# A change to a kernel

A Trainium2 kernel in raw Bass. Each change is traced through the code before it is run; then its result is given, and at the end why.

## The inputs

From the reference program:

~~~python
kernel_name = 'mk_sandwich_d1_jaxref_r8_6a41fa'
~~~

The reference program's inputs, by name, type and shape:

~~~text
L0_attn_x: float32 [16, 256, 128]
L0_attn_w_q: float32 [128, 128]
L0_attn_b_q: float32 [128]
L0_attn_w_k: float32 [128, 128]
L0_attn_b_k: float32 [128]
L0_attn_w_v: float32 [128, 128]
L0_attn_b_v: float32 [128]
L0_attn_w_o: float32 [128, 128]
L0_attn_b_o: float32 [128]
L0_ffn_gate_w: float32 [32, 128]
L0_ffn_e_bias: float32 [32]
L0_ffn_up_w: float32 [32, 64, 128]
L0_ffn_down_w: float32 [32, 128, 64]
L0_ffn_shared_up_w: float32 [256, 128]
L0_ffn_shared_down_w: float32 [128, 256]
~~~

## The kernel

This version passes the check below. Parts that the changes do not touch are left out, as marked.

~~~python
from contextlib import ExitStack
import numpy as np
import concourse.bass as bass
from concourse import mybir
F32 = mybir.dt.float32
BF16 = mybir.dt.bfloat16
I32 = mybir.dt.int32
ALU = mybir.AluOpType
ACT = mybir.ActivationFunctionType
AX = mybir.AxisListType
P = 128
NB, T, D = 16, 256, 128
H, DK = 16, 8
TH = T // P
NT = NB * TH
NBLK = H // 2
UB = NBLK // 2
NU = 2 * NB
SLOTS = 6
Q_PARTS = (0, 0, 0, 1, 1, 2)
K_PARTS = (0, 1, 2, 0, 1, 0)
QK_ROWS = SLOTS * DK
# ... lines 23 to 28 stand in the diff
ROUTED_SCALE = 2.5
SI = 256
TILE = 512
NTILE = NB * T // TILE
C4 = TILE // P
# ... lines 34 to 39 stand in the diff
LN_LINKS = 16
RT_LINKS = 38
# ... lines 42 to 48 left out
def block_kernel(nc, x, wq, wk, wv, wo, bq, bk, bv, bo, gate, ebias, up, shup, down, shdown,
                 ident_f, ident_b, sel, out):
    with ExitStack() as ctx:
        def sb(name, shape, dt=F32):
            return ctx.enter_context(nc.sbuf_tensor(name, shape, dt))
        def ps(name, shape):
            return ctx.enter_context(nc.psum_tensor(name, shape, F32))
        def sem(name):
            return ctx.enter_context(nc.semaphore(name))
        q_scratch = nc.dram_tensor("q_scratch", (NB, SLOTS, 4, DK, UB, T), BF16).ap()
        k_scratch = nc.dram_tensor("k_scratch", (NB, SLOTS, 4, DK, UB, T), BF16).ap()
        xbig = sb("xbig", [P, NT, D])
        ybig = sb("ybig", [P, NT, D])
        wq_sb, wk_sb = sb("wq_sb", [P, D]), sb("wk_sb", [P, D])
        wv_sb, wo_sb = sb("wv_sb", [P, D]), sb("wo_sb", [P, D])
        bqk_sb = sb("bqk_sb", [P, 2])
        bv_sb, bo_sb = sb("bv_sb", [P, TH, D]), sb("bo_sb", [P, TH, D])
        gate_sb = sb("gate_sb", [P, E])
# ... lines 67 to 69 left out
        idf, idb = sb("idf", [P, P]), sb("idb", [P, P], BF16)
        sel_sb = sb("sel_sb", [3 * E, RBLK, P], BF16)
        stats = sb("stats", [P, NT, 6])
        rs1, nm1 = sb("rs1", [P, NT]), sb("nm1", [P, NT])
# ... lines 74 to 78 left out
        xn = sb("xn", [P, TH, D])
        xnT = [sb(f"xnT{i}", [P, T]) for i in range(2)]
        q_parts, k_parts = sb("q_parts", [P, 3, T], BF16), sb("k_parts", [P, 3, T], BF16)
        q_rest, k_rest = sb("q_rest", [P, T]), sb("k_rest", [P, T])
        qp = [sb(f"qp{i}", [P, 2, UB, T], BF16) for i in range(RING)]
        kp = [sb(f"kp{i}", [P, UB, T], BF16) for i in range(RING)]
# ... lines 85 to 88 left out
        mT_sb = [sb(f"mT{i}", [2 * M_ROWS * UB, T], BF16) for i in range(2)]
        probs = [sb(f"probs{j}", [P, TH, 2, T]) for j in range(NBLK)]
        oT_sb = sb("oT_sb", [P, 4, T])
        o_rec = sb("o_rec", [P, TH, H])
        o_sb = sb("o_sb", [P, TH, D])
        onT = sb("onT", [P, T])
        yn = sb("yn", [P, C4, D])
        xn2 = sb("xn2", [P, C4, D])
        xT = [sb(f"xT{i}", [P, TILE]) for i in range(2)]
        e_sb = sb("e_sb", [P, C4, E])
        score, choice = sb("score", [P, C4, E]), sb("choice", [P, C4, E])
        pair_hi, pair_lo = sb("pair_hi", [P, C4 * GROUPS, 2]), sb("pair_lo", [P, C4 * GROUPS, 2])
        g_top, g_mid, g_low = (sb(f"g_{n}", [P, C4 * GROUPS]) for n in ("top", "mid", "low"))
        g_score = sb("g_score", [P, C4, GROUPS])
        top8 = sb("top8", [P, C4, 8])
        above, need = sb("above", [P, C4, E]), sb("need", [P, C4])
        tied = [sb(f"tied{i}", [P, C4, E // 2 + E]) for i in range(3)]
        picked_g, picked = sb("picked_g", [P, C4, GROUPS]), sb("picked", [P, C4, E])
        w_sum, comb, c_rest = sb("w_sum", [P, C4]), sb("comb", [P, C4, E]), sb("c_rest", [P, C4, E])
        c_parts = sb("c_parts", [P, C4, 3, E], BF16)
        cT = [sb(f"cT{i}", [3 * E, TILE], BF16) for i in range(2)]
        r_sb = [sb(f"r{i}", [P, TILE]) for i in range(2)]
        r2_sb = [sb(f"rr{i}", [P, TILE]) for i in range(2)]
        h_sb = [sb(f"h{i}", [P, TILE]) for i in range(HRING)]
        fT_sb = sb("fT_sb", [P, TILE])
# ... lines 114 to 126 stand in the diff
        wb_loaded = sem("wb_loaded")
        preset = sem("preset")
        ones_set = sem("ones_set")
        ln1_done = sem("ln1_done")
# ... lines 131 to 133 left out
        xnT_kept = sem("xnT_kept")
        qk_done = sem("qk_done")
        part1_done = sem("part1_done")
        rest_done = sem("rest_done")
# ... lines 138 to 140 left out
        packed = [sem(f"packed{i}") for i in range(RING)]
        v_done = sem("v_done")
        v_kept = sem("v_kept")
# ... lines 144 to 148 left out
        mT_kept = sem("mT_kept")
        m_packed = [sem(f"m_packed{i}") for i in range(RING)]
        s2_done = sem("s2_done")
        exp_done = sem("exp_done")
# ... lines 153 to 156 left out
        o_kept = sem("o_kept")
        onT_done = sem("onT_done")
        onT_kept = sem("onT_kept")
        y_done = sem("y_done")
        y_kept = sem("y_kept")
# ... lines 162 to 168 left out
        xT_kept = sem("xT_kept")
        logit_done = sem("logit_done")
        e_done = sem("e_done")
        cparts_done = sem("cparts_done")
        cT_done = sem("cT_done")
        cT_kept = sem("cT_kept")
# ... lines 175 to 191 left out
        def _(sp):
            xd = x.rearrange("(n p) d -> p n d", p=P)
            sp.dma_start(xbig[:, 0:4], xd[:, 0:4]).then_inc(xq_loaded[0], 16)
            sp.dma_start(wq_sb[:, :], wq).then_inc(wa_loaded, 16)
            sp.dma_start(wk_sb[:, :], wk).then_inc(wa_loaded, 16)
            sp.dma_start(idf[:, :], ident_f).then_inc(wa_loaded, 16)
            sp.dma_start(bqk_sb[:, 0:1], bq.unsqueeze(1)).then_inc(wa_loaded, 16)
            sp.dma_start(bqk_sb[:, 1:2], bk.unsqueeze(1)).then_inc(wa_loaded, 16)
            sp.dma_start(wv_sb[:, :], wv).then_inc(wa_loaded, 16)
            for th in range(TH):
                sp.dma_start(bv_sb[:, th], bv.unsqueeze(0).to_broadcast((P, D))).then_inc(wa_loaded, 16)
            sp.dma_start(xbig[:, 4:NT], xd[:, 4:NT]).then_inc(xq_loaded[1], 16)
            sp.dma_start(idb[:, :], ident_b).then_inc(wa_loaded, 16)
            sp.dma_start(wo_sb[:, :], wo).then_inc(wa_loaded, 16)
            for th in range(TH):
                sp.dma_start(bo_sb[:, th], bo.unsqueeze(0).to_broadcast((P, D))).then_inc(wa_loaded, 16)
            def write_parts(b):
                sp.wait_ge(part3_done, b + 1)
                for parts, which, scratch in ((q_parts, Q_PARTS, q_scratch), (k_parts, K_PARTS, k_scratch)):
                    s = 0
                    while s < SLOTS:
# ... lines 213 to 217 left out
                        src = (parts[:, which[s]:which[s] + n, :] if n > 1 and step
                               else parts[:, which[s]:which[s] + 1, :].to_broadcast((P, n, T)))
                        sp.dma_start(dst, src).then_inc(scratch_done[b % 2], 16)
                        s += n
            def load_unit(u):
# ... lines 223 to 229 stand in the diff
                        sp.dma_start(dst, scratch[b, :, 2 * half + hh].rearrange("s d j t -> s d (j t)")
                                     ).then_inc(packed[u % RING], 16)
            def load_max(u):
                sp.wait_ge(mT_kept, u + 1)
                for hh in range(2):
                    at, n = 2 * QK_ROWS + M_ROWS * hh, M_ROWS * UB
                    sp.dma_start(qp[u % RING][at:at + M_ROWS, hh], mT_sb[u % 2][n * hh:n * (hh + 1), :]
                                 ).then_inc(m_packed[u % RING], 16)
            sp.wait_ge(preset, 1)
            sp.wait_ge(ones_set, 1)
# ... lines 240 to 245 left out
            wb = [(gate_sb[:, :], gate), (up_sb[:, 0:RBLK], up), (up_sb[:, RBLK:FBLK], shup),
                  (down_sb[:, 0:RBLK], down), (down_sb[:, RBLK:FBLK], shdown), (sel_sb[:, :, :], sel)]
            wb += [(ebias_sb[:, c], ebias.unsqueeze(0).to_broadcast((P, E))) for c in range(C4)]
            assert len(wb) == N_WB
            for b in range(NB):
# ... lines 251 to 258 left out
                if b == 1:
                    for dst, src in wb:
                        sp.dma_start(dst, src).then_inc(wb_loaded, 16)
            od = out.rearrange("(n p) d -> p n d", p=P)
            for i in range(NTILE):
                sp.wait_ge(ot_done, i + 1)
                sp.dma_start(od[:, C4 * i:C4 * (i + 1)], ot[i % 2][:, :, :]).then_inc(stored[i % 2], 16)
            for par in range(2):
                sp.wait_ge(stored[par], 16 * (NTILE // 2))
        @block.gpsimd
        def _(pool):
            for i in range(RING):
                ins = nc.gpsimd.memset(qp[i][:, :, :, :].rearrange("p a b c -> p (a b c)").bitcast(F32), 0.0)
# ... lines 272 to 275 left out
            for i in range(2):
                nc.gpsimd.memset(vv[i][:, :, :, DK + 1:VC], 0.0)
                ins = nc.gpsimd.memset(vv[i][:, :, :, DK:DK + 1], 1.0)
            ins.then_inc(preset, 1)
            def split_max(u):
                pool.wait_ge(max_done, 2 * UB * (u + 1))
                if u >= 1:
                    pool.wait_ge(mT_done, u)
                link = Link(pool, mparts_link, 3 * u)
                m, zero = mneg[u % 2], m_zero[:, :, :, :]
                link(nc.gpsimd.tensor_tensor(m_parts[:, :, :, 0], m[:, :, :, :], zero, ALU.add))
                link(nc.gpsimd.tensor_tensor(m_rest[:, :, :, :], m[:, :, :, :], m_parts[:, :, :, 0], ALU.subtract))
                link(nc.gpsimd.tensor_tensor(m_parts[:, :, :, 1], m_rest[:, :, :, :], zero, ALU.add))
                nc.gpsimd.tensor_tensor(m_parts[:, :, :, 2], m_rest[:, :, :, :], m_parts[:, :, :, 1],
                                        ALU.subtract).then_inc(mparts_done, 1)
            for u in range(NU - 1):
                split_max(u)
            def residual1(i):
                pool.wait_ge(yn_done, i + 1)
                xi = xbig[:, C4 * i:C4 * (i + 1)]
                nc.gpsimd.tensor_tensor(xi, xi, yn[:, :, :], ALU.add).then_inc(x1_done, 1)
            def residual2(i):
                pool.wait_ge(fn_done, i + 1)
                if i >= 2:
                    pool.wait_ge(stored[i % 2], 16 * (i // 2))
                nc.gpsimd.tensor_tensor(ot[i % 2][:, :, :], xbig[:, C4 * i:C4 * (i + 1)], fn[:, :, :],
                                        ALU.add).then_inc(ot_done, 1)
            residual1(0)
            split_max(NU - 1)
            for i in range(NTILE):
                if i + 1 < NTILE:
                    residual1(i + 1)
                if i >= 1:
                    residual2(i - 1)
            residual2(NTILE - 1)
        @block.scalar
        def _(act):
            def normalise(out_, in_, rs, nm):
                return nc.scalar.activation(out_, in_, ACT.Identity, bias=nm, scale=rs)
# ... lines 315 to 321 stand in the diff
                    t = TH * b + th
                    ins = normalise(xn[:, th], xbig[:, t], rs1[:, t:t + 1], nm1[:, t:t + 1])
                ins.then_inc(xn_done, 1)
            def keep_xnT(b):
# ... lines 326 to 338 stand in the diff
                copy(q_parts[:, 1], q_rest[:, :])
                copy(k_parts[:, 1], k_rest[:, :]).then_inc(part2_done, 1)
            def keep_mT(u):
# ... lines 342 to 354 stand in the diff
                    act.wait_ge(o_done, TH * b)
                copy(oT_sb[:, 2 * half:2 * half + 2, :], pO[:, :, :]).then_inc(oT_kept, 1)
            def keep_onT(b):
# ... lines 358 to 364 stand in the diff
                    if i >= 1:
                        act.wait_ge(x1_done, i)
                for cc in (c, c + 1):
                    ins = normalise(yn[:, cc], ybig[:, C4 * i + cc], rs2[:, cc:cc + 1], nm2[:, cc:cc + 1])
                if c:
                    ins.then_inc(yn_done, 1)
            def norm_x1(i, c):
# ... lines 372 to 375 left out
                for cc in (c, c + 1):
                    ins = normalise(xn2[:, cc], xbig[:, C4 * i + cc], rs3[:, cc:cc + 1], nm3[:, cc:cc + 1])
                if c:
                    ins.then_inc(xn2_done, 1)
            def keep_xT(i):
# ... lines 381 to 397 stand in the diff
                nc.scalar.activation(r_sb[k % 2][:, :], pU[k % 2], ACT.Relu).then_inc(relu_done, 1)
                act.wait_ge(relu_done, n + 1)
# ... lines 400 to 407 left out
            def keep_fT(i):
# ... lines 409 to 411 left out
                copy(fT_sb[:, :], pF[i % 2]).then_inc(fT_kept, 1)
            def norm_f(i, c):
# ... lines 414 to 417 left out
                for cc in (c, c + 1):
                    ins = normalise(fn[:, cc], pN[:, D * cc:D * (cc + 1)], rs4[:, cc:cc + 1], nm4[:, cc:cc + 1])
                if c:
# ... lines 421 to 464 stand in the diff
                    relu_square(i, k)
                    if i == 0:
                        if k == 0:
                            keep_oT(NB - 1, 1)
                        if k == 4:
                            keep_onT(NB - 1)
                    if k == 2 and i >= 1:
                        keep_fT(i - 1)
                    if i + 1 < NTILE:
# ... lines 474 to 477 left out
                        if k == 9:
                            keep_xT(i + 1)
                        if k == 10:
                            exp_logits(i + 1)
# ... lines 482 to 489 left out
        def _(dve):
            def norm_stats(link, tiles, rs, nm, before_write=None):
                n = len(tiles)
                for c, src in enumerate(tiles):
                    ins = nc.vector.bn_stats(stats[:, c, :], src)
                link(ins)
                v, t, y0, m, d = (w[:, 0:n] for w in (nw_v, nw_t, nw_i, nw_m, nw_d))
                even, odd = stats[:, 0:n, 0:3], stats[:, 0:n, 3:6]
                nc.vector.tensor_tensor(d, even[:, :, 1], odd[:, :, 1], ALU.subtract)
                nc.vector.tensor_tensor(m, even[:, :, 1], odd[:, :, 1], ALU.add)
                link(nc.vector.tensor_tensor(v, even[:, :, 2], odd[:, :, 2], ALU.add))
                link(nc.vector.scalar_tensor_tensor(out=d, in0=d, scalar=0.25, in1=d, op0=ALU.mult, op1=ALU.mult))
                link(nc.vector.scalar_tensor_tensor(out=v, in0=v, scalar=1.0 / D, in1=d, op0=ALU.mult, op1=ALU.add))
                link(nc.vector.tensor_scalar(v, v, EPS, None, ALU.add))
                link(nc.vector.tensor_scalar(y0, v.bitcast(I32), 1, None, ALU.arith_shift_right))
                if before_write:
                    dve.wait_ge(*before_write)
                link(nc.vector.tensor_scalar(rs.bitcast(I32), y0, -1.0, float(RSQRT_MAGIC), ALU.mult, ALU.add))
                for _ in range(3):
                    link(nc.vector.tensor_tensor(t, rs, rs, ALU.mult))
                    link(nc.vector.scalar_tensor_tensor(out=t, in0=t, scalar=-0.5, in1=v, op0=ALU.mult, op1=ALU.mult))
                    link(nc.vector.scalar_tensor_tensor(out=rs, in0=t, scalar=1.5, in1=rs, op0=ALU.add, op1=ALU.mult))
                return nc.vector.scalar_tensor_tensor(out=nm, in0=m, scalar=-0.5, in1=rs,
                                                      op0=ALU.mult, op1=ALU.mult)
# ... lines 514 to 520 stand in the diff
            def part3(b):
                dve.wait_ge(part2_done, b + 1)
                nc.vector.tensor_tensor(q_parts[:, 2], q_rest[:, :], q_parts[:, 1], ALU.subtract)
                nc.vector.tensor_tensor(k_parts[:, 2], k_rest[:, :], k_parts[:, 1], ALU.subtract).then_inc(part3_done, 1)
            def keep_v(b):
                dve.wait_ge(v_done, b + 1)
# ... lines 527 to 533 stand in the diff
                if k == 0 and u >= 2:
                    dve.wait_ge(mparts_done, u - 1)
                for hh in range(2):
                    dve.wait_ge(s1_done, 2 * (UB * u + k) + hh + 1)
                    nc.vector.tensor_reduce(mneg[u % 2][:, :, hh, k], pS1[hh][:, :].rearrange("p (a s) -> p a s", a=TH),
# ... lines 539 to 545 stand in the diff
                    dve.wait_ge(onT_done, b)
                nc.vector.tensor_tensor(o_sb[:, th].rearrange("p (h d) -> p h d", h=H), o[:, :, 0:DK],
                                        o_rec[:, th].unsqueeze(2).to_broadcast((P, H, DK)),
                                        ALU.mult).then_inc(o_kept, 1)
# ... lines 550 to 556 stand in the diff
                dve.wait_ge(y_kept, 2 * (i + 1))
                norm_stats(link, [ybig[:, C4 * i + c] for c in range(C4)], rs2[:, :], nm2[:, :],
                           (yn_done, i) if i >= 1 else None).then_inc(ln2_done, 1)
                assert link.n == LN_LINKS
            def stats_x1(i):
                link = Link(dve, ln3_link, LN_LINKS * i)
                dve.wait_ge(x1_done, i + 1)
                norm_stats(link, [xbig[:, C4 * i + c] for c in range(C4)], rs3[:, :], nm3[:, :],
                           (xn2_done, i) if i >= 1 else None).then_inc(ln3_done, 1)
                assert link.n == LN_LINKS
            def stats_f(i):
                link = Link(dve, ln4_link, LN_LINKS * i)
                dve.wait_ge(f_done, i + 1)
                norm_stats(link, [pN[:, D * c:D * (c + 1)] for c in range(C4)], rs4[:, :], nm4[:, :],
                           (fn_done, i) if i >= 1 else None).then_inc(ln4_done, 1)
                assert link.n == LN_LINKS
            def pick(link, values, least, n, want, picked_):
                pad = E // 2
                ab = above[:, :, 0:n]
                flat = lambda i, s=0: tied[i][:, :, pad - s:pad - s + n]
                least = least.to_broadcast((P, C4, n))
# ... lines 578 to 589 left out
            def route_scores(link, i):
                dve.wait_ge(e_done, i + 1)
# ... lines 592 to 602 left out
            def route_groups(link):
                for c in range(C4):
                    ins = nc.vector.max(top8[:, c], g_score[:, c])
                link(ins)
                pick(link, g_score[:, :, :], top8[:, :, TOPG - 1:TOPG], GROUPS, TOPG, picked_g[:, :, :])
                g = choice[:, :, :].rearrange("p c (g m) -> p (c g) m", g=GROUPS)
                link(nc.vector.tensor_tensor(g, g, picked_g[:, :, :].rearrange("p c g -> p (c g)").unsqueeze(2)
                                             .to_broadcast((P, C4 * GROUPS, E // GROUPS)), ALU.mult))
            def route_experts(link):
                for c in range(C4):
                    ins = nc.vector.max(top8[:, c], choice[:, c])
                link(ins)
                pick(link, choice[:, :, :], top8[:, :, TOPK - 1:TOPK], E, TOPK, picked[:, :, :])
            def route_weights(link, i):
# ... lines 617 to 626 left out
                link(nc.vector.tensor_tensor(c_rest[:, :, :], comb[:, :, :], c_parts[:, :, 0], ALU.subtract))
                link(nc.vector.tensor_copy(c_parts[:, :, 1], c_rest[:, :, :]))
                nc.vector.tensor_tensor(c_parts[:, :, 2], c_rest[:, :, :], c_parts[:, :, 1],
                                        ALU.subtract).then_inc(cparts_done, 1)
                assert link.n == RT_LINKS, link.n
            def weigh(i, k):
# ... lines 633 to 637 left out
                nc.vector.tensor_tensor(h_sb[n % HRING][:, :], pC[k % 2], r2_sb[k % 2][:, :],
                                        ALU.mult).then_inc(h_done, 1)
            for i in range(RING):
                ins = nc.vector.memset(kp[i][2 * QK_ROWS:P, :, :], 1.0)
            ins.then_inc(ones_set, 1)
            link = Link(dve, ln1_link, 0)
            dve.wait_ge(xq_loaded[0], 16)
            norm_stats(link, [xbig[:, t] for t in range(4)], rs1[:, 0:4], nm1[:, 0:4]).then_inc(ln1_done, 1)
            dve.wait_ge(wa_loaded, 16 * N_WA)
            dve.wait_ge(preset, 2)
# ... lines 648 to 689 stand in the diff
                for k in range(RBLK):
                    weigh(i, k)
                    if i == 0:
                        if k in (2, 3):
                            norm_o(NB - 1, k - 2)
                        if k == 6:
                            keep_y(NB - 1)
                    if i + 1 < NTILE:
# ... lines 698 to 701 left out
                        if k == 10:
                            route_scores(rt, i + 1)
                        if k == 11:
                            route_groups(rt)
                        if k == 12:
                            route_experts(rt)
                        if k == 13:
                            route_weights(rt, i + 1)
# ... lines 710 to 713 left out
        def _(pe):
            mm, tr = nc.tensor.matmul, nc.tensor.transpose
# ... lines 716 to 731 stand in the diff
                slot, n = u % RING, 2 * (UB * u + k) + hh
                if k == 0 and hh == 0:
                    pe.wait_ge(packed[slot], 4 * 16 * (u // RING + 1))
                if n >= 2:
                    pe.wait_ge(max_done, n - 1)
                for th in range(TH):
                    ins = mm(pS1[hh][:, T * th:T * (th + 1)], qp[slot][0:2 * QK_ROWS, hh, k, P * th:P * (th + 1)],
                             kp[slot][0:2 * QK_ROWS, k, :], start=True, stop=True)
# ... lines 740 to 756 stand in the diff
                    pe.wait_ge(oT_kept, 2 * b + g // 2)
                for sh in range(TH):
                    for h in range(4):
                        ins = mm(pO[VC * h:VC * (h + 1), g % 2], vv[b % 2][:, sh, 4 * g + h, :],
                                 probs[2 * g + h // 2][:, sh, h % 2, :], start=sh == 0, stop=sh == TH - 1)
                ins.then_inc(pv_done, 1)
# ... lines 763 to 802 stand in the diff
                if n >= 2:
                    pe.wait_ge(relu_done, n - 1)
                mm(pU[k % 2], up_sb[:, k], xT[i % 2][:, :], start=True, stop=True).then_inc(up_done, 1)
            def spread_block(i, k):
                if k == 0:
                    pe.wait_ge(cT_kept, i + 1)
                if RBLK * i + k >= 2:
                    pe.wait_ge(h_done, RBLK * i + k - 1)
                mm(pC[k % 2], sel_sb[:, k], cT[i % 2][:, :], start=True, stop=True).then_inc(spread_done, 1)
            def down_block(n):
# ... lines 813 to 819 left out
                mm(pF[i % 2], down_sb[:, k], h_sb[n % HRING][:, :], start=k == 0,
                   stop=k == FBLK - 1).then_inc(down_done, 1)
            def transpose_f(i):
                pe.wait_ge(fT_kept, i + 1)
                if i >= 1:
                    pe.wait_ge(fn_done, i)
                for c in range(C4):
# ... lines 827 to 915 stand in the diff
                    up_block(i, k)
# ... lines 917 to 920 left out
                    if i == 0:
# ... lines 922 to 928 stand in the diff
                        if k == 6:
                            project_y(NB - 1)
                        if k == 8:
                            pe.wait_ge(y_kept, NB)
                    elif k == 4:
# ... lines 934 to 988 left out
~~~

## The check

Each version is built for the chip and then run in the instruction-level simulator with its race detector on. The run must end, and the outputs must be finite and agree with the reference within bounds. A version can fail by a data race, a semaphore race, a deadlock, NaN or inf, wrong values, a read of memory that it has not written, or a refusal by the build. The simulator fills memory that was never written with NaN and refuses most reads of bytes that still belong to an earlier tile.

## Change 1, to the kernel above

~~~diff
--- before.py
+++ after.py
@@ -23,6 +23,7 @@
 M_ROWS = 3
 DIFF_ROWS = 2 * QK_ROWS + 2 * M_ROWS
 RING = 4
+S2_RING = 3
 SCALE = float(DK) ** -0.5
 VC = 32
 E, EI, GROUPS, TOPG, TOPK = 32, 64, 8, 4, 6
@@ -34,6 +35,7 @@
 RBLK = E * EI // P
 FBLK = RBLK + SI // P
 HRING = 3
+AHEAD = 3
 LAG = 2
 EPS = 1e-5
 RSQRT_MAGIC = 0x5F3759DF
@@ -114,13 +116,13 @@
         fn = sb("fn", [P, C4, D])
         ot = [sb(f"ot{i}", [P, C4, D]) for i in range(2)]
         pS1 = [ps(f"pS1_{i}", [P, TILE]) for i in range(2)]
-        pS2 = [ps(f"pS2_{i}", [P, TH, 2, T]) for i in range(2)]
+        pS2 = [ps(f"pS2_{i}", [P, 2, T]) for i in range(S2_RING)]
         pO = ps("pO", [P, 2, T])
-        pM = ps("pM", [P, TILE])
-        pMb = pM[:, :].bitcast(BF16)
+        pX, pY = ps("pX", [P, TILE]), ps("pY", [P, TILE])
+        pXb = pX[:, :].bitcast(BF16)
         pU = [pS1[i][:, :] for i in range(2)]
-        pC = [pS2[0][:, i].rearrange("p a b -> p (a b)") for i in range(2)]
-        pF = [pS2[1][:, i].rearrange("p a b -> p (a b)") for i in range(2)]
+        pC = [pS2[i][:, :, :].rearrange("p a b -> p (a b)") for i in range(2)]
+        pF = [pS2[2][:, :, :].rearrange("p a b -> p (a b)"), pY[:, :]]
         pN = pO[:, :, :].rearrange("p a b -> p (a b)")
         xq_loaded = [sem(f"xq_loaded{i}") for i in range(2)]
         wa_loaded = sem("wa_loaded")
@@ -223,7 +225,7 @@
                 b, half = divmod(u, 2)
                 sp.wait_ge(scratch_done[b % 2], N_PARTS * (b // 2 + 1))
                 if u >= RING:
-                    sp.wait_ge(s2_done, UB * (u - RING + 1))
+                    sp.wait_ge(s2_done, TH * UB * (u - RING + 1))
                 for hh in range(2):
                     rows = slice(QK_ROWS * hh, QK_ROWS * (hh + 1))
                     for dst, scratch in ((qp[u % RING][rows, hh], q_scratch), (kp[u % RING][rows], k_scratch)):
@@ -315,7 +317,7 @@
             def copy(out_, in_):
                 return nc.scalar.activation(out_, in_, ACT.Copy)
             def norm_x(b):
-                act.wait_ge(ln1_done, 1 if b < 2 else 2)
+                act.wait_ge(ln1_done, 1 if b < 2 else 2 if b < AHEAD else 3)
                 if b >= 1:
                     act.wait_ge(xnT_done, b)
                 for th in range(TH):
@@ -326,13 +328,13 @@
                 act.wait_ge(xnT_done, b + 1)
                 if b >= 2:
                     act.wait_ge(v_done, b - 1)
-                copy(xnT[b % 2][:, :], pM[:, 0:T]).then_inc(xnT_kept, 1)
+                copy(xnT[b % 2][:, :], pX[:, 0:T]).then_inc(xnT_kept, 1)
             def part1(b):
                 act.wait_ge(qk_done, b + 1)
                 if b >= 1:
                     act.wait_ge(scratch_done[(b - 1) % 2], N_PARTS * ((b - 1) // 2 + 1))
-                nc.scalar.activation(q_parts[:, 0], pM[:, 0:T], ACT.Identity, bias=bqk_sb[:, 0:1])
-                nc.scalar.activation(k_parts[:, 0], pM[:, T:2 * T], ACT.Identity,
+                nc.scalar.activation(q_parts[:, 0], pX[:, 0:T], ACT.Identity, bias=bqk_sb[:, 0:1])
+                nc.scalar.activation(k_parts[:, 0], pX[:, T:2 * T], ACT.Identity,
                                      bias=bqk_sb[:, 1:2]).then_inc(part1_done, 1)
             def part2(b):
                 act.wait_ge(rest_done, b + 1)
@@ -342,13 +344,15 @@
                 act.wait_ge(mT_done, u + 1)
                 if u >= 2:
                     act.wait_ge(m_packed[(u - 2) % RING], 2 * 16 * ((u - 2) // RING + 1))
-                copy(mT_sb[u % 2][:, :], pMb[0:2 * M_ROWS * UB, 0:T]).then_inc(mT_kept, 1)
+                copy(mT_sb[u % 2][:, :], pXb[0:2 * M_ROWS * UB, 0:T]).then_inc(mT_kept, 1)
             def exp(b, j):
-                act.wait_ge(s2_done, NBLK * b + j + 1)
                 if b >= 1:
                     act.wait_ge(pv_done, 4 * (b - 1) + j // 2 + 1)
-                nc.scalar.activation(probs[j][:, :, :, :], pS2[j % 2][:, :, :, :], ACT.Exp,
-                                     scale=SCALE).then_inc(exp_done, 1)
+                for sh in range(TH):
+                    n = TH * (NBLK * b + j) + sh
+                    act.wait_ge(s2_done, n + 1)
+                    nc.scalar.activation(probs[j][:, sh], pS2[n % S2_RING][:, :, :], ACT.Exp,
+                                         scale=SCALE).then_inc(exp_done, 1)
             def keep_oT(b, half):
                 act.wait_ge(pv_done, 4 * b + 2 * half + 2)
                 if b >= 1:
@@ -358,7 +362,7 @@
                 act.wait_ge(onT_done, b + 1)
                 if b >= 1:
                     act.wait_ge(y_done, b)
-                copy(onT[:, :], pM[:, 0:T]).then_inc(onT_kept, 1)
+                copy(onT[:, :], pY[:, 0:T]).then_inc(onT_kept, 1)
             def norm_y(i, c):
                 if c == 0:
                     act.wait_ge(ln2_done, i + 1)
@@ -381,17 +385,17 @@
                 act.wait_ge(x2T_done, i + 1)
                 if i >= 2:
                     act.wait_ge(up_done, FBLK * (i - 1))
-                copy(xT[i % 2][:, :], pM[:, :]).then_inc(xT_kept, 1)
+                copy(xT[i % 2][:, :], pX[:, :]).then_inc(xT_kept, 1)
             def exp_logits(i):
                 act.wait_ge(logit_done, i + 1)
                 if i >= 1:
                     act.wait_ge(cparts_done, i)
-                nc.scalar.activation(e_sb[:, :, :], pM[:, 0:C4 * E], ACT.Exp, scale=-1.0).then_inc(e_done, 1)
+                nc.scalar.activation(e_sb[:, :, :], pX[:, 0:C4 * E], ACT.Exp, scale=-1.0).then_inc(e_done, 1)
             def keep_cT(i):
                 act.wait_ge(cT_done, i + 1)
                 if i >= 2:
                     act.wait_ge(spread_done, RBLK * (i - 1))
-                copy(cT[i % 2][:, :], pMb[0:3 * E, 0:TILE]).then_inc(cT_kept, 1)
+                copy(cT[i % 2][:, :], pXb[0:3 * E, 0:TILE]).then_inc(cT_kept, 1)
             def relu_square(i, k):
                 n = FBLK * i + k
                 act.wait_ge(up_done, n + 1)
@@ -421,44 +425,46 @@
                     ins.then_inc(fn_done, 1)
             act.wait_ge(wa_loaded, 16 * N_WA)
             act.wait_ge(xq_loaded[0], 16)
-            for b in range(2):
+            for b in range(AHEAD):
                 norm_x(b)
                 keep_xnT(b)
                 part1(b)
-                part2(b)
+                if b + 1 < AHEAD:
+                    part2(b)
             keep_mT(0)
             for b in range(NB):
-                proj = b + 2 < NB
+                proj = b + AHEAD < NB
                 for j in range(NBLK):
-                    if j == 0 and proj:
-                        norm_x(b + 2)
-                    if j == 1:
+                    exp(b, j)
+                    if j == 0:
+                        if b - 1 + AHEAD < NB:
+                            part2(b - 1 + AHEAD)
                         keep_mT(2 * b + 1)
-                    if j == 5 and b + 1 < NB:
-                        keep_mT(2 * b + 2)
-                    if j == 6:
-                        keep_oT(b, 0)
-                    if j == 7 and b >= 1:
-                        keep_onT(b - 1)
-                    exp(b, j)
-                    if j == 0 and proj:
-                        keep_xnT(b + 2)
                     if j == 1 and b >= 1:
                         keep_oT(b - 1, 1)
                     if j == 2 and proj:
-                        part1(b + 2)
-                    if j == 3 and proj:
-                        part2(b + 2)
-                    if b == NB - 2:
+                        norm_x(b + AHEAD)
+                    if j == 4:
+                        if proj:
+                            keep_xnT(b + AHEAD)
+                        if b == NB - 2:
+                            keep_xT(0)
+                        if b >= 1:
+                            keep_onT(b - 1)
+                    if j == 5:
+                        if b + 1 < NB:
+                            keep_mT(2 * b + 2)
+                        keep_oT(b, 0)
+                    if j == 7:
+                        if proj:
+                            part1(b + AHEAD)
+                        if b == NB - 2:
+                            exp_logits(0)
+                    if b == NB - 3:
                         if j in (2, 3):
                             norm_y(0, 2 * (j - 2))
                         if j in (6, 7):
                             norm_x1(0, 2 * (j - 6))
-                    if b == NB - 1:
-                        if j == 0:
-                            keep_xT(0)
-                        if j == 2:
-                            exp_logits(0)
             keep_cT(0)
             for i in range(NTILE):
                 for k in range(FBLK):
@@ -514,7 +520,7 @@
             def rest(b):
                 dve.wait_ge(part1_done, b + 1)
                 for i, (left, parts) in enumerate(((q_rest, q_parts), (k_rest, k_parts))):
-                    ins = nc.vector.scalar_tensor_tensor(out=left[:, :], in0=pM[:, T * i:T * (i + 1)],
+                    ins = nc.vector.scalar_tensor_tensor(out=left[:, :], in0=pX[:, T * i:T * (i + 1)],
                                                          scalar=bqk_sb[:, i:i + 1], in1=parts[:, 0],
                                                          op0=ALU.add, op1=ALU.subtract)
                 ins.then_inc(rest_done, 1)
@@ -527,7 +533,7 @@
                 if b >= 2:
                     dve.wait_ge(pv_done, 4 * (b - 1))
                 nc.vector.tensor_tensor(vv[b % 2][:, :, :, 0:DK],
-                                        pM[:, 0:T].rearrange("p (a h d) -> p a h d", a=TH, h=H),
+                                        pY[:, 0:T].rearrange("p (a h d) -> p a h d", a=TH, h=H),
                                         bv_sb[:, :, :].rearrange("p a (h d) -> p a h d", h=H),
                                         ALU.add).then_inc(v_kept, 1)
             def row_max(u, k):
@@ -539,7 +545,7 @@
                                             AX.X, ALU.max, negate=True).then_inc(max_done, 1)
             def norm_o(b, th):
                 dve.wait_ge(o_done, TH * b + th + 1)
-                o = pM[:, :].rearrange("p (h c) -> p h c", c=VC)
+                o = (pX, pY)[th][:, :].rearrange("p (h c) -> p h c", c=VC)
                 nc.vector.reciprocal(o_rec[:, th], o[:, :, DK]).then_inc(rec_done, 1)
                 dve.wait_ge(rec_done, TH * b + th + 1)
                 if b >= 1:
@@ -550,7 +556,7 @@
             def keep_y(b):
                 dve.wait_ge(y_done, b + 1)
                 nc.vector.tensor_tensor(ybig[:, TH * b:TH * (b + 1)],
-                                        pM[:, 0:T].rearrange("p (a e) -> p a e", a=TH), bo_sb[:, :, :],
+                                        pY[:, 0:T].rearrange("p (a e) -> p a e", a=TH), bo_sb[:, :, :],
                                         ALU.add).then_inc(y_kept, 1)
             def stats_y(i):
                 link = Link(dve, ln2_link, LN_LINKS * i)
@@ -648,42 +654,44 @@
             rest(0)
             part3(0)
             keep_v(0)
+            dve.wait_ge(xq_loaded[1], 16)
+            norm_stats(link, [xbig[:, t] for t in (4, 5)], rs1[:, 4:6], nm1[:, 4:6]).then_inc(ln1_done, 1)
             rest(1)
             part3(1)
-            dve.wait_ge(xq_loaded[1], 16)
-            norm_stats(link, [xbig[:, t] for t in range(4, NT)], rs1[:, 4:NT], nm1[:, 4:NT]).then_inc(ln1_done, 1)
+            rest(2)
+            norm_stats(link, [xbig[:, t] for t in range(6, NT)], rs1[:, 6:NT], nm1[:, 6:NT]).then_inc(ln1_done, 1)
             for u in range(2):
                 for k in range(UB):
                     row_max(u, k)
             rt = Link(dve, rt_link, 0)
             for b in range(NB):
-                proj = b + 2 < NB
                 for j in range(NBLK):
-                    if j == 3 and proj:
-                        rest(b + 2)
-                    if j == 4 and proj:
-                        part3(b + 2)
                     if b + 1 < NB:
                         row_max(2 * b + 2 + j // UB, j % UB)
-                        if j == 3:
+                    if j == 1:
+                        if b - 1 + AHEAD < NB:
+                            part3(b - 1 + AHEAD)
+                        if b + 1 < NB:
                             keep_v(b + 1)
-                    if j in (4, 5) and b >= 1:
-                        norm_o(b - 1, j - 4)
-                    if j == 7 and b >= 1:
+                    if j in (2, 3) and b >= 1:
+                        norm_o(b - 1, j - 2)
+                    if j == 6 and b >= 1:
                         keep_y(b - 1)
-                    if b == NB - 2 and j == 0:
+                    if j == 7 and b + AHEAD < NB:
+                        rest(b + AHEAD)
+                    if b == NB - 3 and j == 0:
                         stats_y(0)
-                    if b == NB - 2 and j == 5:
+                    if b == NB - 3 and j == 5:
                         stats_x1(0)
                     if b == NB - 1:
-                        if j == 2:
+                        if j == 0:
                             dve.wait_ge(wb_loaded, 16 * N_WB)
                             route_scores(rt, 0)
+                        if j == 1:
+                            route_groups(rt)
+                        if j == 2:
+                            route_experts(rt)
                         if j == 3:
-                            route_groups(rt)
-                        if j == 4:
-                            route_experts(rt)
-                        if j == 6:
                             route_weights(rt, 0)
             for i in range(NTILE):
                 rt = Link(dve, rt_link, RT_LINKS * (i + 1))
@@ -716,16 +724,16 @@
             def transpose_x(b):
                 pe.wait_ge(xn_done, b + 1)
                 for th in range(TH):
-                    ins = tr(pM[:, P * th:P * (th + 1)], xn[:, th], idf[:, :])
+                    ins = tr(pX[:, P * th:P * (th + 1)], xn[:, th], idf[:, :])
                 ins.then_inc(xnT_done, 1)
             def project_qk(b):
                 pe.wait_ge(xnT_kept, b + 1)
-                mm(pM[:, 0:T], wq_sb[:, :], xnT[b % 2][:, :], start=True, stop=True)
-                mm(pM[:, T:2 * T], wk_sb[:, :], xnT[b % 2][:, :], start=True, stop=True).then_inc(qk_done, 1)
+                mm(pX[:, 0:T], wq_sb[:, :], xnT[b % 2][:, :], start=True, stop=True)
+                mm(pX[:, T:2 * T], wk_sb[:, :], xnT[b % 2][:, :], start=True, stop=True).then_inc(qk_done, 1)
             def project_v(b):
                 pe.wait_ge(xnT_kept, b + 1)
                 for th in range(TH):
-                    ins = mm(pM[:, D * th:D * (th + 1)], xnT[b % 2][:, P * th:P * (th + 1)], wv_sb[:, :],
+                    ins = mm(pY[:, D * th:D * (th + 1)], xnT[b % 2][:, P * th:P * (th + 1)], wv_sb[:, :],
                              start=True, stop=True)
                 ins.then_inc(v_done, 1)
             def scores_by_query(u, k, hh):
@@ -740,17 +748,15 @@
                 ins.then_inc(s1_done, 1)
             def scores_by_key(b, j, sh):
                 u, k = 2 * b + j // UB, j % UB
-                slot, n = u % RING, NBLK * b + j
+                slot, n = u % RING, TH * (NBLK * b + j) + sh
                 if k == 0 and sh == 0:
                     pe.wait_ge(m_packed[slot], 2 * 16 * (u // RING + 1))
-                if sh == 0 and n >= 2:
-                    pe.wait_ge(exp_done, n - 1)
-                ins = mm(pS2[j % 2][:, sh], kp[slot][0:DIFF_ROWS, k, P * sh:P * (sh + 1)],
-                         qp[slot][0:DIFF_ROWS, :, k, :], start=True, stop=True)
-                if sh == 1:
-                    ins.then_inc(s2_done, 1)
+                if n >= S2_RING:
+                    pe.wait_ge(exp_done, n - S2_RING + 1)
+                mm(pS2[n % S2_RING][:, :, :], kp[slot][0:DIFF_ROWS, k, P * sh:P * (sh + 1)],
+                   qp[slot][0:DIFF_ROWS, :, k, :], start=True, stop=True).then_inc(s2_done, 1)
             def outputs(b, g):
-                pe.wait_ge(exp_done, NBLK * b + 2 * g + 2)
+                pe.wait_ge(exp_done, TH * (NBLK * b + 2 * g + 2))
                 if g == 0:
                     pe.wait_ge(v_kept, b + 1)
                 if g % 2 == 0 and 2 * b + g // 2 >= 1:
@@ -763,40 +769,40 @@
             def transpose_max(u):
                 pe.wait_ge(mparts_done, u + 1)
                 for th in range(TH):
-                    ins = tr(pMb[0:2 * M_ROWS * UB, P * th:P * (th + 1)],
+                    ins = tr(pXb[0:2 * M_ROWS * UB, P * th:P * (th + 1)],
                              m_parts[:, th].rearrange("p a b c -> p (a b c)"), idb[:, :])
                 ins.then_inc(mT_done, 1)
             def transpose_o(b, th):
                 pe.wait_ge(oT_kept, 2 * b + 2)
                 for g in range(4):
-                    ins = tr(pM[:, P * g:P * (g + 1)], oT_sb[:, g, P * th:P * (th + 1)], idf[:, :])
+                    ins = tr((pX, pY)[th][:, P * g:P * (g + 1)], oT_sb[:, g, P * th:P * (th + 1)], idf[:, :])
                 ins.then_inc(o_done, 1)
             def transpose_on(b):
                 pe.wait_ge(o_kept, TH * (b + 1))
                 for th in range(TH):
-                    ins = tr(pM[:, P * th:P * (th + 1)], o_sb[:, th], idf[:, :])
+                    ins = tr(pY[:, P * th:P * (th + 1)], o_sb[:, th], idf[:, :])
                 ins.then_inc(onT_done, 1)
             def project_y(b):
                 pe.wait_ge(onT_kept, b + 1)
                 for th in range(TH):
-                    ins = mm(pM[:, D * th:D * (th + 1)], onT[:, P * th:P * (th + 1)], wo_sb[:, :],
+                    ins = mm(pY[:, D * th:D * (th + 1)], onT[:, P * th:P * (th + 1)], wo_sb[:, :],
                              start=True, stop=True)
                 ins.then_inc(y_done, 1)
             def transpose_x1(i):
                 pe.wait_ge(xn2_done, i + 1)
                 for c in range(C4):
-                    ins = tr(pM[:, P * c:P * (c + 1)], xn2[:, c], idf[:, :])
+                    ins = tr(pX[:, P * c:P * (c + 1)], xn2[:, c], idf[:, :])
                 ins.then_inc(x2T_done, 1)
             def logits(i):
                 pe.wait_ge(xT_kept, i + 1)
                 for c in range(C4):
-                    ins = mm(pM[:, E * c:E * (c + 1)], xT[i % 2][:, P * c:P * (c + 1)], gate_sb[:, :],
+                    ins = mm(pX[:, E * c:E * (c + 1)], xT[i % 2][:, P * c:P * (c + 1)], gate_sb[:, :],
                              start=True, stop=True)
                 ins.then_inc(logit_done, 1)
             def transpose_c(i):
                 pe.wait_ge(cparts_done, i + 1)
                 for c in range(C4):
-                    ins = tr(pMb[0:3 * E, P * c:P * (c + 1)], c_parts[:, c].rearrange("p a e -> p (a e)"), idb[:, :])
+                    ins = tr(pXb[0:3 * E, P * c:P * (c + 1)], c_parts[:, c].rearrange("p a e -> p (a e)"), idb[:, :])
                 ins.then_inc(cT_done, 1)
             def up_block(i, k):
                 n = FBLK * i + k
@@ -827,89 +833,80 @@
                     ins = tr(pN[:, P * c:P * (c + 1)], fT_sb[:, P * c:P * (c + 1)], idf[:, :])
                 ins.then_inc(f_done, 1)
             pe.wait_ge(wa_loaded, 16 * N_WA)
-            transpose_x(0)
-            project_qk(0)
-            pe.wait_ge(rest_done, 1)
-            project_v(0)
-            pe.wait_ge(v_kept, 1)
-            transpose_x(1)
-            project_qk(1)
+            for b in range(AHEAD):
+                if b >= 1:
+                    pe.wait_ge(rest_done, b)
+                transpose_x(b)
+                project_qk(b)
+                if b == 0:
+                    project_v(0)
+            pe.wait_ge(rest_done, AHEAD)
             for u in range(2):
                 for k in range(UB):
                     for hh in range(2):
                         scores_by_query(u, k, hh)
                 if u == 0:
-                    pe.wait_ge(rest_done, 2)
                     transpose_max(0)
             for b in range(NB):
-                proj = b + 2 < NB
+                proj = b + AHEAD < NB
                 last = b == NB - 1
                 for j in range(NBLK):
-                    if j == 1:
-                        if proj:
-                            pe.wait_ge(xnT_kept, b + 3)
-                        elif last:
-                            pe.wait_ge(xT_kept, 1)
-                        else:
-                            pe.wait_ge(mT_kept, 2 * b + 1)
-                            pe.wait_ge(y_kept, b - 1)
-                        transpose_max(2 * b + 1)
-                    if j == 5 and not last:
-                        pe.wait_ge(v_kept, b + 2)
-                        if b >= 1:
-                            pe.wait_ge(o_kept, TH * (b - 1) + 1)
-                        transpose_max(2 * b + 2)
                     for hh in range(2):
                         if not last:
                             scores_by_query(2 * b + 2 + j // UB, j % UB, hh)
                         scores_by_key(b, j, hh)
-                    if j == 0 and (proj or last):
-                        pe.wait_ge(mT_kept, 2 * b + 1)
-                        if b >= 2:
-                            pe.wait_ge(y_kept, b - 1)
+                    if j == 0:
+                        if b - 1 + AHEAD < NB:
+                            pe.wait_ge(rest_done, b + AHEAD)
+                        elif last:
+                            pe.wait_ge(e_done, 1)
+                        transpose_max(2 * b + 1)
+                    if j == 1:
+                        if b >= 1:
+                            outputs(b - 1, 3)
+                        if not last:
+                            if b >= 2:
+                                pe.wait_ge(y_kept, b - 1)
+                            project_v(b + 1)
+                    if j == 2 and b >= 1:
+                        pe.wait_ge(mT_kept, 2 * b + 2)
+                        transpose_o(b - 1, 0)
+                    if j == 3:
+                        if b >= 1:
+                            pe.wait_ge(*((y_kept, b - 1) if last else (v_kept, b + 2)))
+                            transpose_o(b - 1, 1)
+                        outputs(b, 0)
+                    if j == 4:
+                        pe.wait_ge(*((o_kept, TH * (b - 1) + 1) if b >= 1 else (mT_kept, 2)))
                         if proj:
-                            transpose_x(b + 2)
-                        else:
+                            transpose_x(b + AHEAD)
+                        if b == NB - 2:
                             transpose_x1(0)
-                    if j == 1 and b >= 1:
-                        outputs(b - 1, 3)
-                    if j == 1 and last:
-                        pe.wait_ge(mT_kept, NU)
+                        if b >= 1:
+                            transpose_on(b - 1)
+                    if j == 5:
+                        if not last:
+                            if proj:
+                                pe.wait_ge(xnT_kept, b + AHEAD + 1)
+                            elif b == NB - 2:
+                                pe.wait_ge(xT_kept, 1)
+                            transpose_max(2 * b + 2)
+                        if b >= 1:
+                            project_y(b - 1)
+                        outputs(b, 1)
+                    if j == 6 and proj:
+                        pe.wait_ge(mT_kept, 2 * b + 3)
+                        project_qk(b + AHEAD)
+                    if j == 6 and b == NB - 2:
+                        pe.wait_ge(mT_kept, 2 * b + 3)
                         pe.wait_ge(wb_loaded, 16 * N_WB)
                         logits(0)
-                    if j == 2 and proj:
-                        pe.wait_ge(mT_kept, 2 * b + 2)
-                        project_qk(b + 2)
-                    if j == 3:
-                        if not last:
-                            pe.wait_ge(mT_kept, 2 * b + 2)
-                            if proj:
-                                pe.wait_ge(rest_done, b + 3)
-                            project_v(b + 1)
-                        outputs(b, 0)
-                    if j == 4 and b >= 1:
+                    if j == 7:
                         if last:
-                            pe.wait_ge(e_done, 1)
-                        else:
-                            pe.wait_ge(v_kept, b + 2)
-                        transpose_o(b - 1, 0)
-                    if j == 5:
-                        if b >= 1:
-                            pe.wait_ge(o_kept, TH * (b - 1) + 1)
-                            if not last:
-                                pe.wait_ge(mT_kept, 2 * b + 3)
-                            transpose_o(b - 1, 1)
-                        outputs(b, 1)
-                    if j == 6 and b >= 1:
-                        transpose_on(b - 1)
-                    if j == 7:
-                        if b >= 1:
-                            project_y(b - 1)
+                            transpose_c(0)
                         outputs(b, 2)
-            pe.wait_ge(y_kept, NB - 1)
-            transpose_c(0)
             pe.wait_ge(max_done, H * NB)
-            pe.wait_ge(exp_done, NBLK * NB)
+            pe.wait_ge(exp_done, TH * NBLK * NB)
             for i in range(NTILE):
                 for k in range(FBLK):
                     n = FBLK * i + k
@@ -922,7 +919,7 @@
                         if k == 0:
                             outputs(NB - 1, 3)
                         if k in (2, 3):
-                            pe.wait_ge(*((cT_kept, 1) if k == 2 else (o_kept, TH * NB - 1)))
+                            pe.wait_ge(*((cT_kept, 1) if k == 2 else (y_kept, NB - 1)))
                             transpose_o(NB - 1, k - 2)
                         if k == 4:
                             transpose_on(NB - 1)
~~~

### Trace

1. The hunks, in diff order.
   - New constants are S2_RING = 3 and AHEAD = 3.
   - PSUM: pS2 becomes three [P,2,T] tensors, and pM becomes pX and pY. pC is pS2[0] and pS2[1]; pF is pS2[2] and pY.
   - SP: `load_unit` waits s2_done with TH*UB*(u-RING+1).
   - ACT: ln1_done thresholds become 1, 2, 3; pM reads move to pX or pY; exp runs once per sh with its own exp_done; the prologue and j schedule change; LayerNorm 2 and 3 of tile 0 move to b == NB-3, and xT/logits work moves to b == NB-2.
   - DVE: reads of pX and pY, three norm_stats calls, and a new schedule with `stats_y(0)` and `stats_x1(0)` at b == NB-3.
   - PE: the same bank split, s2_done per sh, and a new order of transposes and waits.
   - The gpsimd block has no hunk.

2. PSUM space. Before: pS1 2 banks, pS2 2x2, pO 1, pM 1, for 8. After: 2 + 3x1 + 1 + 2 = 8. Each pS2 tensor is 2*256*4 = 2048 bytes, exactly one bank. The Trainium skill's PSUM page gives 8 banks and one bank per matmul output, so both the total and each output fit.

3. The pS2 ring. `n = TH * (NBLK * b + j) + sh`, and PE waits `exp_done, n - S2_RING + 1` when n >= 3. For n = 3 the wait is 1, so exp 0 has read bank 0. For n = 255 it is 253, so exp 252 has read bank 0. ACT waits n+1 on s2_done. `outputs(b, g)` waits TH*(8b+2g+2), which covers both sh halves. The final wait is 256. The ring closes.

4. Ring of xnT. Does three-ahead projection overwrite one of two xnT buffers? `keep_xnT(b)` waits `v_done, b - 1`. For b = 2 that is 1, so project_v(0) has read xnT[0]. For b = 3 it is 2, so project_v(1), issued at b=0 j=1, has read xnT[1]. Closed by that wait.

5. Bank pX across an iteration.
   - At j=0 PE waits rest_done b+3 before transpose_max(2b+1), after rest(b+2).
   - At j=2, mT_kept 2b+2 precedes transpose_o(b-1,0).
   - At j=4, o_kept 2(b-1)+1 precedes transpose_x(b+3).
   - At j=5, xnT_kept b+4 precedes transpose_max(2b+2). At j=6, mT_kept 2b+3 precedes project_qk.
   - At b=14 j=0 there is no explicit wait, but scores_by_key(14,0,0) waits m_packed for u=28. `load_max(28)` follows mT_kept 29, which closes it.

6. Bank pY. The removed `pe.wait_ge(v_kept, 1)` is replaced by rest_done 2 and 3, because DVE runs keep_v(0) before rest(1). The PSUM page says the VectorE queue is strict FIFO. At b=1 j=1, project_v(2) follows rest_done 4, and rest(3) comes after keep_v(1). For b >= 2, y_kept b-1 guards it. At j=3, v_kept b+2 (y_kept 14 at the last b) precedes transpose_o into pY; o_kept 2b precedes transpose_on. No unordered access appears.

7. LayerNorm 1. Tiles 4 and 5 follow xq_loaded[1] and raise ln1_done to 2; tiles 6 to 31 raise it to 3. norm_x(2) uses tiles 4 and 5, and norm_x(3) waits 3. The values are written before they are read.

8. Prologue progress. ACT part1(2) needs scratch_done[1] from write_parts(1), which needs part3(1); DVE issues part3(1) before rest(2). SP's exact order around this is in left-out lines, so only the printed dependencies are followed. Nothing printed blocks.

9. The moved LayerNorm work, with the gpsimd order beside it. DVE now has `if b == NB - 3 and j == 5: stats_x1(0)`, that is b=13, j=5. `stats_x1(0)` begins with `dve.wait_ge(x1_done, i + 1)`, threshold 1. The only increment shown is in `residual1`, on gpsimd. Where does residual1(0) stand in that queue? The block reads `for u in range(NU - 1): split_max(u)`, then `residual1(0)`, then `split_max(NU - 1)`. NU = 32, so split_max(0) to split_max(30) come first.

10. What split_max(30) needs. `pool.wait_ge(max_done, 2 * UB * (u + 1))` is 2*4*31 = 248. DVE produces max_done through `row_max(2 * b + 2 + j // UB, j % UB)`, two increments per call. Units 0 and 1 give 16. Iterations b=0 to 12 give 13*8*2 = 208, so 224. At b=13, j=0 to 5 give 12 more, so 236 when DVE reaches stats_x1(0). split_max(28) needs 232 and can run. split_max(29) needs 240 and cannot. Unit 30 belongs to b=14, j=0 to 3.

11. Could anything else raise max_done or x1_done? max_done comes only from DVE's own row_max, behind the blocked wait. x1_done comes only from residual1, behind split_max(29) and split_max(30). DVE waits for gpsimd, and gpsimd waits for DVE instructions later in DVE's queue. The cycle does not depend on timing. The earlier placement, b = 14 and j = 5, came after row_max(30,3) at j=3, where max_done had already reached 248.

12. Is the cycle reached? stats_y(0) at b=13 j=0 needs only y_kept 2, long satisfied. norm_y(0) at ACT j=2,3 needs ln2_done 1 and proceeds. Other waits up to there progress: ACT work after exp(b,j) needs PE work no later than j+1, and DVE work at j needs PE or ACT work at most of that j. PE then stops too, since scores_by_query needs max_done above 236, and ACT stops at norm_x1 on ln3_done.

13. Later places. transpose_c(0) at b=15 j=7 follows o_kept 29 for pX. pF[1] on pY is first used for i=1, after PE's y_kept NB wait. Neither offers an earlier fault.

14. Weighing. Bank splits, rings and thresholds hold on the printed lines. The cycle between stats_x1(0) at b=13 and gpsimd's split_max(29) and split_max(30) ahead of residual1(0) is certain on every schedule and comes before any output is stored. The forecast is a deadlock.

Verdict before the run: it deadlocks (chance of passing: 3 in 100).

### Result

The version deadlocked.

~~~text
DeadlockException: Deadlock detected!
simulate(): machine quiescent with 31 timeline(s) still parked — deadlock:
  core 0 I-1810: parked on SemWait { wait: SyncWait { sync_type: semaphore, id: 152, ant_name: Some("ln3_done"), wait_mode: sem_ge_imm, wait_value: Some(1), wait_reg: None }, receive_overhead_ns: 8 }
  core 0 I-3846: parked on SemWait { wait: SyncWait { sync_type: semaphore, id: 151, ant_name: Some("x1_done"), wait_mode: sem_ge_imm, wait_value: Some(1), wait_reg: None }, receive_overhead_ns: 7 }
[cut]
~~~

## Trying a fix

Steps 9 to 11 found it: I-3846, on x1_done 1, is stats_x1(0); I-1810, on ln3_done 1, is ACT's norm_x1(0, 0). The rest is cut. residual1(0) must stand between split_max(28), which needs 232, and split_max(29), which needs 240.

~~~diff
--- before.py
+++ after.py
@@ -291,5 +291,5 @@
                 nc.gpsimd.tensor_tensor(m_parts[:, :, :, 2], m_rest[:, :, :, :], m_parts[:, :, :, 1],
                                         ALU.subtract).then_inc(mparts_done, 1)
-            for u in range(NU - 1):
+            for u in range(NU - 3):
                 split_max(u)
             def residual1(i):
@@ -304,5 +304,6 @@
                                         ALU.add).then_inc(ot_done, 1)
             residual1(0)
-            split_max(NU - 1)
+            for u in range(NU - 3, NU):
+                split_max(u)
             for i in range(NTILE):
                 if i + 1 < NTILE:
~~~

At 236, split_max(28) has its 232, and residual1(0) needs only yn_done 1 from norm_y(0, 2) at b=13, j=3, which depends on no later unit. split_max(29) is first needed by transpose_max(29) at b=14, j=0, so the delay closes no new cycle. All 32 units still run in order. The remaining risk is a fault after b=13 that the deadlock hid, in bank sharing or left-out lines; a pass is likely. Chance of passing: 87 in 100.

The patched version passed the check.

The pass confirms that `residual1(0)` after `split_max(28)` cures the cycle; the patched version was not run on a chip. The try is right that `residual1(0)` must come before `split_max(29)`, but it need not come after `split_max(28)`. On the printed lines a place right after `split_max(27)` would do as well, since `split_max(28)` is first needed by `transpose_max(28)` at b = 13, j = 5, and `norm_y(0, 2)` at j = 3 needs nothing from it. Naming `norm_x1(0, 0)` rests on left-out lines. `split_max(29)` now also follows `yn_done`; the change stays whole. Moving `stats_x1(0)` back past `row_max(30, 3)`, and the work that follows from it with it, would also break this cycle on the printed lines; that was not run.

## Why change 1 failed

The rule comes from the code: a wait must not need, directly or through the queues of other engines, an instruction that is queued behind that wait. Before the change, `stats_x1(0)` stood behind `row_max(30, 3)` on DVE, so every unit ahead of `residual1(0)` on gpsimd could finish. The Trainium skill's page on debugging hangs names an unsatisfiable set of semaphore waits as a cause, so a chip would hang too (not run).

The trace in hindsight. The forecast was right. Steps 9 to 11 decided it, and their counts hold on recount. Step 12 also foresaw the stop on `ln3_done`, though the wait in `norm_x1` is in left-out lines. Step 8 rested partly on left-out SP lines; the first run settles that the prologue does not block, since it reached `stats_x1(0)`. The bank orders of steps 5 and 6 are supported by the pass of the patched version, which changes only the gpsimd order.

To carry over. When a change moves a consumer earlier on one engine, count what every instruction ahead of its producer in the other engine's queue still waits for, even when that engine's block has no hunk.
